# A change to a kernel

A Trainium2 kernel in raw Bass. Each change is traced through the code before it is run; then its result is given, and at the end why.

## The inputs

From the reference program:

~~~python
kernel_name = 'mk_seq_preln_d2_jaxref_r8_f82ad9'
~~~

The reference program's inputs, by name, type and shape:

~~~text
L0_attn_x: float32 [8, 512, 128]
L0_attn_Wq: float32 [128, 128]
L0_attn_bq: float32 [128]
L0_attn_Wk: float32 [128, 128]
L0_attn_bk: float32 [128]
L0_attn_Wv: float32 [128, 128]
L0_attn_bv: float32 [128]
L0_attn_Wr: float32 [128, 512]
L0_attn_br: float32 [512]
L0_attn_Wo: float32 [128, 128]
L0_attn_bo: float32 [128]
L0_ffn_Wr: float32 [8, 128]
L0_ffn_A: float32 [8, 64, 128]
L0_ffn_Bw: float32 [8, 128, 64]
L1_attn_Wq: float32 [128, 128]
L1_attn_bq: float32 [128]
L1_attn_Wk: float32 [128, 128]
L1_attn_bk: float32 [128]
L1_attn_Wv: float32 [128, 128]
L1_attn_bv: float32 [128]
L1_attn_Wo: float32 [128, 128]
L1_attn_bo: float32 [128]
L1_attn_Wd: float32 [64, 64]
L1_attn_bd: float32 [64]
L1_attn_Wg: float32 [64, 128]
L1_attn_bg: float32 [64]
L1_attn_Wgp: float32 [128, 64]
L1_attn_bgp: float32 [128]
L1_ffn_router_w: float32 [128, 8]
L1_ffn_w0_kernel: float32 [8, 128, 688]
L1_ffn_w1_kernel: float32 [8, 128, 688]
L1_ffn_wo_kernel: float32 [8, 688, 128]
~~~

## The kernel

This version passes the check below. Parts that the changes do not touch are left out, as marked.

~~~python
from contextlib import ExitStack
import concourse.bass as bass
from concourse import mybir
F32, F16, BF16, U32 = mybir.dt.float32, mybir.dt.float16, mybir.dt.bfloat16, mybir.dt.uint32
ALU = mybir.AluOpType
ACT = mybir.ActivationFunctionType
AX = mybir.AxisListType
B, S, D = 8, 512, 128
NT = S // 128
H0, DH0, DR = 16, 8, 32
SCALE0 = 1.0 / (DH0 + DR) ** 0.5
K0 = 3 * (DH0 + DR)
E0, R0 = 8, 64
H1, DH1 = 8, 16
SCALE1 = DH1 ** -0.5
K1 = 6 * DH1
TOPK = max(int(S * 0.1), 1)
ROUNDS = -(-TOPK // 8)
RING = 8
WINDOW = 16
AIM = TOPK - 0.5 - WINDOW / 2
Z0 = 1.38
DAMP = 0.65
DENSITY = S * 0.39894228 * 2.718281828 ** (-Z0 * Z0 / 2)
TI = H1 * NT
GRP = TI // 4
TIE = 2.0 ** -20
G2 = H1 * H1
STREAM = 3
E1, FH = 8, 688
FC = -(-FH // 128)
FL = FH - 128 * (FC - 1)
HALF = FC // 2 * 128
CAP = (int(2.0 * S / E1) + 3) // 4 * 4
SLOTS = E1 * CAP
EPS = 1e-5
LEAD = 19
ATTEND0, AFTER0, MIX0, PROJ1, AHEAD = 1, 191.5, 205.5, 222.5, 256.5
RANK, RANKED, ATTEND1, AFTER1, ROUTE, EXPERTS = 3, 112.8, 130.8, 197.4, 211.4, 242.5
PARTS1 = PROJ1 + 26
LINKS, RANK_COST, MAX_COST = 12, 6.1, 1.3
BEHIND, BEHIND_RANK = 0.83, 2.3
QPARTS, KPARTS = (0, 0, 0, 1, 1, 2), (0, 1, 2, 0, 1, 0)
class Signal:
    def __init__(self, sem):
        self.sem, self.count = sem, 0
    def one(self):
        self.count += 1
        return 1
    def dma(self):
        self.count += 16
        return 16
def timed(steps, costs, begin, end):
    out, at = [], 0
    for what, cost in zip(steps, costs):
        out.append((begin + (end - begin) * at / sum(costs), *what))
        at += cost
    return out
def attention_steps(heads, maxima):
    out, done, before = [], 0, None
    def run_ahead(n):
        nonlocal done
        for _ in range(min(n, heads * NT - done) if maxima else 0):
            out.append(("max", done, 0, 0))
            done += 1
            if done % 16 == 0:
                out.append(("maxrow", done // 16 - 1, 0, 0))
# ... lines 68 to 89 left out
    def counts(r, g):
        return [("count", r, i) for i in range(g * GRP, (g + 1) * GRP)] + [("next", r, g)] * (r == 0)
# ... lines 92 to 101 left out
def interleave(*halves):
    heads = [[next(h), n, h] for n, h in enumerate(halves)]
    while heads:
        head = min(heads, key=lambda x: (x[0], x[1]))
        place = next(head[2], None)
        if place is None:
            heads.remove(head)
        else:
            assert place >= head[0]
            head[0] = place
def two_layers(nc, a, out):
    STEPS0 = timed(*attention_steps(H0, True), ATTEND0, AFTER0)
    STEPS1 = timed(*attention_steps(H1, False), ATTEND1, AFTER1)
    STEPS_RANK = timed(*rank_steps(), RANK, RANKED - 8)
    ranks = [at for at, what, *_ in STEPS_RANK if what == "rank"]
    LINK = (ranks[1] - ranks[0]) / LINKS
    with ExitStack() as ctx:
        def sb(name, shape, dt=F32):
            return ctx.enter_context(nc.sbuf_tensor(name, shape, dt))
        signals = []
        def signal(name):
            signals.append(Signal(ctx.enter_context(nc.semaphore(name))))
            return signals[-1]
        parts0_dram = nc.dram_tensor("parts0", (2, 2 + NT, 128, S), F16, kind="Internal").ap()
        parts1_dram = nc.dram_tensor("parts1", (2, 3, 128, S), BF16, kind="Internal").ap()
        ones0_dram = nc.dram_tensor("ones0", (H0, S), F16, kind="Internal").ap()
        ones1_dram = nc.dram_tensor("ones1", (6 * H1 * NT, 128), BF16, kind="Internal").ap()
# ... lines 129 to 156 left out
        def halves(name, shape, dt=F32):
            return [sb(f"{name}_{n}", shape, dt) for n in range(2)]
        xin = sb("xin", [128, NT, D])
# ... lines 160 to 246 left out
        PS = ctx.enter_context(nc.psum_tensor("PS", [128, 8, 512], F32))
        def both(name):
            return [signal(f"{name}_{n}") for n in range(3)]
# ... lines 250 to 259 left out
        x_loaded = signal("x_loaded")
        var_ready = both("var_ready")
        rstd_ready = both("rstd_ready")
        xn_ready = both("xn_ready")
# ... lines 264 to 269 left out
        v0_ready = signal("v0_ready")
        parts0_out = signal("parts0_out")
        stack0 = signal("stack0")
# ... lines 273 to 286 left out
        xsum_ready = both("xsum_ready")
# ... lines 288 to 310 left out
        var_psum = signal("var_psum")
        var1_ready = signal("var1_ready")
# ... lines 313 to 358 left out
        out_ready = signal("out_ready")
        of_a_turn = range(arrived.sem.num, out_ready.sem.num + 1)
        def turn_over(engine, name):
            engine.drain().then_inc(arrived.sem, 1)
            engine.wait_ge(go[name].sem, 1)
            engine.sem_clear(go[name].sem)
        def turns(engine, ahead, front, back, end):
            def turn(*halves):
                for s in signals:
                    s.count = 0
                interleave(*halves)
                end()
            turn(ahead(0, False))
            turn(front(0, False), ahead(1, True))
            with engine.Fori(1, B - 1) as n:
                turn(front(n, True), back(n - 1), ahead(n + 1, True))
            turn(front(B - 1, True), back(B - 2))
            turn(back(B - 1))
        block = ctx.enter_context(nc.Block())
        def bank(i, n=1):
            return PS[:, i:i + n, :].rearrange("p b f -> p (b f)")
        def turned(i):
            return PS[:, i, :].rearrange("p (t c) -> p t c", t=4)
        @block.sync
        def _(sp):
# ... lines 384 to 393 left out
                (wo1[:], a["L1_attn_Wo"]), (bias1[:, 0:1], a["L1_attn_bq"]), (bias1[:, 1:2], a["L1_attn_bk"]),
                (bv1[:], a["L1_attn_bv"]), (bo1[:], a["L1_attn_bo"].broadcast_to([128, D])),
                (bd1[0:G2, :], a["L1_attn_bd"]), (bd1[G2:, :], a["L1_attn_bd"]),
                (wg1[:], a["L1_attn_Wg"]), (bg1[:], a["L1_attn_bg"]),
                (wgp1[:], a["L1_attn_Wgp"]), (bgp1[:], a["L1_attn_bgp"]),
                (router[:], a["L1_ffn_router_w"]),
            ]
            for dst, src in loads:
                sp.dma_start(dst, src).then_inc(w_ready.sem, w_ready.dma())
            sp.wait_ge(zero_ready.sem, 2)
            sp.wait_ge(pool_step.sem, 2)
            for h in range(2):
                sp.dma_start(wd1[h * G2:(h + 1) * G2, h * G2:(h + 1) * G2], a["L1_attn_Wd"]
                             ).then_inc(w_ready.sem, w_ready.dma())
            sp.dma_start(ones0_dram, onesrow0[:]).then_inc(ones_ready.sem, ones_ready.dma())
            for h in range(2):
                sp.dma_start(ones1_dram[3 * H1 * NT * h:3 * H1 * NT * (h + 1), :], ones_bf[0:3 * H1 * NT, :]
                             ).then_inc(ones_ready.sem, ones_ready.dma())
            sp.wait_ge(ones_ready.sem, 16 * 3)
            sp.sem_inc(out_stored.sem, 16)
            def ahead(b, after_front):
                yield 5
                if after_front:
                    sp.wait_ge(xsum_ready[0].sem, NT)
                sp.dma_start(xin[:], a["L0_attn_x"][b].rearrange("(t p) d -> p t d", p=128)
                             ).then_inc(x_loaded.sem, x_loaded.dma())
                yield AHEAD + 25
                sp.wait_ge(hi0.sem, 2 + NT)
                sp.dma_start(parts0_dram[0].rearrange("i p t -> p i t"), dense0[:, 0, :, :]
                             ).then_inc(parts0_out.sem, parts0_out.dma())
                yield AHEAD + 27
                sp.wait_ge(lo0.sem, 2 + NT)
                sp.dma_start(parts0_dram[1].rearrange("i p t -> p i t"), dense0[:, 1, :, :]
                             ).then_inc(parts0_out.sem, parts0_out.dma())
                yield AHEAD + 30
                if after_front:
                    sp.wait_ge(var_psum.sem, 1)
                sp.wait_ge(parts0_out.sem, parts0_out.count)
                for blk, (qp, kp) in enumerate(((0, 0), (0, 1), (1, 0))):
                    for dst, part, own in ((q0s, qp, 0), (k0s, kp, 1)):
                        sp.dma_start(dst[DR * blk:DR * (blk + 1), :, :],
                                     parts0_dram[part, 2:].rearrange("i (h j) t -> j (i h) t", j=DR)
                                     ).then_inc(stack0.sem, stack0.dma())
                        sp.dma_start(dst[3 * DR + DH0 * blk:3 * DR + DH0 * (blk + 1), :, :],
                                     parts0_dram[part, own].rearrange("(h j) t -> j h t", j=DH0)
                                     ).then_inc(stack0.sem, stack0.dma())
                sp.dma_start(k0s[K0:K0 + 1, :, :], ones0_dram.rearrange("(o h) t -> o h t", o=1)
                             ).then_inc(stack0.sem, stack0.dma())
                sp.wait_ge(stack0.sem, stack0.count)
            def front(b, paired):
                for at, what, g, kt, i, to in STEPS0:
                    if what == "maxrow":
                        yield at + BEHIND
                        sp.wait_ge(max_negated.sem, g + 1)
                        sp.dma_start(q0s[K0:K0 + 1, 4 * g:4 * g + 4, :].rearrange("o h (t q) -> o (h t) q", q=128),
                                     nmax0[:, g, :]).then_inc(max_row.sem, max_row.dma())
                yield PARTS1
                sp.wait_ge(parts1_ready.sem, 2)
                sp.dma_start(parts1_dram.rearrange("w i p t -> p w i t"), dense1[:]
                             ).then_inc(parts1_out.sem, parts1_out.dma())
                yield PARTS1 + 2
                sp.wait_ge(parts1_out.sem, parts1_out.count)
                if paired:
                    sp.wait_ge(o_turned[1].sem, 1)
                for w, dst, order in ((0, q1s, QPARTS), (1, k1s, KPARTS)):
                    for blk, part in enumerate(order):
                        sp.dma_start(dst[DH1 * blk:DH1 * (blk + 1), :, :],
                                     parts1_dram[w, part].rearrange("(h j) t -> j h t", j=DH1)
                                     ).then_inc(stack1.sem, stack1.dma())
                sp.dma_start(k1s[K1:K1 + 6, :, :], ones1_dram.rearrange("(a h c) f -> a h (c f)", a=6, h=H1)
                             ).then_inc(stack1.sem, stack1.dma())
                sp.wait_ge(stack1.sem, stack1.count)
            def back(b):
                def load_expert(e):
                    ready, slot = stream[e % STREAM], e % STREAM
                    for dst, src in (
                            (w0[:, slot, 0:FH], a["L1_ffn_w0_kernel"][e]), (w1[:, slot, 0:FH], a["L1_ffn_w1_kernel"][e]),
                            (wo[:, slot, 0:FC - 1, :], a["L1_ffn_wo_kernel"][e, 0:128 * (FC - 1), :]
                             .rearrange("(c h) m -> h c m", h=128)),
                            (wo[0:FL, slot, FC - 1, :], a["L1_ffn_wo_kernel"][e, 128 * (FC - 1):, :])):
                        sp.dma_start(dst, src).then_inc(ready.sem, ready.dma())
                yield 4
                sp.wait_ge(out_stored.sem, 16)
                sp.sem_clear(out_stored.sem)
                yield 8
                for e in range(STREAM):
                    load_expert(e)
                yield RANKED + 6
                for part in range(3):
                    sp.wait_ge(edge_split.sem, part + 1)
                    for w in range(2):
                        row = K1 + 3 * w + part
                        sp.dma_start(q1s[row:row + 1, :, :].rearrange("o h (t q) -> o (h t) q", q=128),
                                     edge_parts[32 * w:32 * w + 32, part, :]
                                     ).then_inc(edge_rows.sem, edge_rows.dma())
                for e in range(E1 - STREAM):
                    yield EXPERTS + 6 * e + 8.5
                    sp.wait_ge(ye_psum.sem, e + 1)
                    load_expert(e + STREAM)
                yield EXPERTS + 6 * E1 + 6
                sp.wait_ge(out_ready.sem, 1)
                sp.dma_start(out[b].rearrange("(t p) d -> p t d", p=128), xres[1][:]
                             ).then_inc(out_stored.sem, out_stored.dma())
            turns(sp, ahead, front, back, lambda: turn_over(sp, "sp"))
            sp.wait_ge(out_stored.sem, 16)
        @block.gpsimd
        def _(pool):
            pool.memset(ident[:], 0.0).then_inc(pool_step.sem, 1)
            pool.memset(ones_bf[:], 1.0).then_inc(pool_step.sem, 1)
            pool.memset(head_ones[:], 1.0).then_inc(pool_step.sem, 1)
# ... lines 504 to 512 left out
            pool.iota(iota_w[:], [[1, WINDOW]], base=1, channel_multiplier=0,
                      allow_small_or_imprecise_dtypes=True).then_inc(const_ready.sem, 1)
            pool.memset(ones_f[:], 1.0).then_inc(const_ready.sem, 1)
            pool.memset(half[:], 0.5).then_inc(const_ready.sem, 1)
# ... lines 517 to 522 left out
            pool.iota(iota8[:], [[1, E1]], base=0, channel_multiplier=0,
                      allow_small_or_imprecise_dtypes=True).then_inc(const_ready.sem, 1)
            pool.iota(iotas[:], [[1, SLOTS]], base=0, channel_multiplier=0,
                      allow_small_or_imprecise_dtypes=True).then_inc(const_ready.sem, 1)
            pool.memset(mhalf[:], -0.5).then_inc(const_ready.sem, 1)
            pool.wait_ge(const_ready.sem, CONSTS)
            pool.wait_ge(w_ready.sem, W_LOADS)
            def inverse_root(p, k):
                pool.wait_ge(var_ready[p].sem, k + 1)
                pool.tensor_tensor(rstd[p][:], veps[p][:], mhalf[:], ALU.pow
                                   ).then_inc(rstd_ready[p].sem, rstd_ready[p].one())
            def ahead(b, after_front):
                yield AHEAD + 2
                inverse_root(2, 0)
            def front(b, paired):
                yield 2
                for t in range(NT):
                    pool.tensor_tensor(xsum[0][:, t, :], xin[:, t, :], bo0[:], ALU.add
                                       ).then_inc(xsum_ready[0].sem, xsum_ready[0].one())
                yield AFTER0 + 6
                inverse_root(0, 0)
                yield AFTER0 + 8
                pool.wait_ge(xn_ready[0].sem, 1)
                pool.tensor_tensor(xsum[0][:], xres[0][:], xn[0][:], ALU.add
                                   ).then_inc(xsum_ready[0].sem, xsum_ready[0].one())
                yield PROJ1 - 5
                inverse_root(0, 1)
                yield PROJ1 + 24
                pool.wait_ge(var1_ready.sem, 1)
                if paired:
                    pool.wait_ge(edges_ready.sem, 1)
                pool.tensor_tensor(sdev[:], rowvar[:], half[:], ALU.pow).then_inc(sdev_ready.sem, sdev_ready.one())
            def back(b):
                yield 1
                for t in range(NT):
                    pool.tensor_tensor(xsum[1][:, t, :], xres[0][:, t, :], bo1[:], ALU.add
                                       ).then_inc(xsum_ready[1].sem, xsum_ready[1].one())
                yield ROUTE + 2
                inverse_root(1, 0)
            turns(pool, ahead, front, back, lambda: turn_over(pool, "pool"))
        @block.tensor
        def _(pe):
            pe.wait_ge(w_ready.sem, W_LOADS)
            pe.wait_ge(const_ready.sem, CONSTS)
            pe.wait_ge(zero_ready.sem, ZEROS)
            for e in range(E0):
                mm = pe.matmul(turned(e // 4)[:, e % 4, :], xeT[0:R0, e * D:(e + 1) * D], ye[0:R0, e, :],
                               start=True, stop=True)
            mm.then_inc(ex0_psum.sem, 1)
            pe.wait_ge(ex0_ready.sem, 1)
            def turn(src, ready, to):
                for t in range(NT):
                    mm = pe.transpose(turned(to)[:, t, :], src[:, t, :], ident[:])
                mm.then_inc(ready.sem, ready.one())
            def by_tokens(to, lhsT, rhs, ready):
                for t in range(NT):
                    mm = pe.matmul(turned(to)[:, t, :], lhsT[:, t * 128:(t + 1) * 128], rhs, start=True, stop=True)
                mm.then_inc(ready.sem, ready.one())
            def turn_averages(p, g, to):
                pe.wait_ge(av_copied[p].sem, g + 1)
                for t in range(NT):
                    mm = pe.transpose(turned(to)[:, t, :], avs[p][:, t * 128:(t + 1) * 128], ident[:])
                mm.then_inc(av_turned[p].sem, av_turned[p].one())
            def ahead(b, after_front):
                yield AHEAD + 6
                if after_front:
                    pe.wait_ge(var1_ready.sem, 1)
                pe.wait_ge(xn_ready[2].sem, 1)
                turn(xn[2], xnT_psum[2], 0)
                ws = [wq0[:], wk0[:]] + [wr0[:, c * 128:(c + 1) * 128] for c in range(NT)]
                for i, w in enumerate(ws):
                    yield AHEAD + 10 + 2 * i
                    pe.wait_ge(xnT_ready[2].sem, 1)
                    if i >= 4:
                        pe.wait_ge(lo0.sem, i - 3)
                    pe.matmul(bank(i % 4), w, xnT[2][:], start=True, stop=True).then_inc(proj0.sem, proj0.one())
                yield AHEAD + 10 + 2 * len(ws)
                pe.wait_ge(lo0.sem, len(ws) - 3)
                by_tokens(len(ws) % 4, xnT[2], wv0[:], proj0)
            def front(b, paired):
                w, free = 0, {}
                for at, what, g, kt, i, to in STEPS0:
                    yield at
                    for n in to:
                        if n in free:
                            pe.wait_ge(free[n][0].sem, free[n][1])
                    if what == "max":
                        h, qt = divmod(g, NT)
                        pe.matmul(bank(to[0]), q0s[0:K0, h, qt * 128:(qt + 1) * 128], k0s[0:K0, h, :],
                                  start=True, stop=True).then_inc(tile_ready.sem, tile_ready.one())
                        free[to[0]] = (tile_maxed, g + 1)
                    elif what == "maxrow":
# ... lines 615 to 618 left out
                    elif what == "score":
# ... lines 620 to 622 left out
                        pe.matmul(bank(to[0]), k0s[0:K0 + 1, h, kt * 128:(kt + 1) * 128],
                                  q0s[0:K0 + 1, h, :], start=True, stop=True).then_inc(score0.sem, score0.one())
                        w += 1
                        free[to[0]] = (prob0, w)
# ... lines 627 to 645 left out
                yield AFTER0 + 8
                pe.wait_ge(xn_ready[0].sem, 1)
                turn(xn[0], xnT_psum[0], 0)
                yield AFTER0 + 10
# ... lines 650 to 656 left out
                yield PROJ1 - 3
                pe.wait_ge(xn_ready[0].sem, 2)
                turn(xn[0], xnT_psum[0], 0)
                yield PROJ1
                pe.wait_ge(xnT_ready[0].sem, 2)
                pe.matmul(bank(1), wk1[:], xnT[0][:], start=True, stop=True).then_inc(proj1.sem, proj1.one())
                pe.matmul(bank(0), wq1[:], xnT[0][:], start=True, stop=True).then_inc(proj1.sem, proj1.one())
                by_tokens(2, xnT[0], wv1[:], proj1)
                yield PROJ1 + 3
# ... lines 666 to 689 left out
                for t in range(NT):
                    mm = pe.matmul(PS[:, 1, t * H1:(t + 1) * H1], qgram[:, t * 128:(t + 1) * 128], head_ones[:],
                                   start=True, stop=True)
                mm.then_inc(var_psum.sem, var_psum.one())
            def back(b):
                def score_rows(i, to):
                    h, qt = divmod(i, NT)
                    return pe.matmul(bank(to), q1s[0:K1, h, qt * 128:(qt + 1) * 128], k1s[0:K1, h, :],
                                     start=True, stop=True)
# ... lines 699 to 718 left out
                with pe.If(pe.value_load(odd_bits[0:1, 2:3]) > 0):
                    for half_of in range(2):
                        word = pe.value_load(odd_bits[0:1, half_of:half_of + 1])
                        with pe.If(word > 0):
                            with pe.Fori(0, TI // 2) as i:
                                with pe.If(((word >> i) & 1) > 0):
                                    pe.matmul(bank(4),
                                              q1tiles[0:K1, bass.ds(half_of * (TI // 2) * 128 + i * 128, 128)],
                                              k1tiles[0:K1, bass.ds(half_of * (H1 // 2) * S + ((i >> 2) & 3) * S, S)],
                                              start=True, stop=True).then_inc(redo_tile.sem, 1)
                                    pe.wait_ge(redo_read.sem, 1)
                                    pe.sem_clear(redo_read.sem)
# ... lines 731 to 738 left out
                for at, what, g, kt, i, to in STEPS1:
# ... lines 740 to 742 left out
                    if what == "score":
# ... lines 744 to 746 left out
                        pe.matmul(bank(4 + to[0]), k1s[0:K1 + 3, h, kt * 128:(kt + 1) * 128],
                                  q1s[0:K1 + 3, h, :], start=True, stop=True).then_inc(shift1.sem, shift1.one())
                        if to[1] in free:
                            pe.wait_ge(free[to[1]][0].sem, free[to[1]][1])
                        pe.matmul(bank(4 + to[1]), k1s[0:K1 + 6, h, kt * 128:(kt + 1) * 128],
                                  q1s[0:K1 + 6, h, :], start=True, stop=True).then_inc(above1.sem, above1.one())
                        w += 1
                        free[to[0]], free[to[1]] = (exp1, w), (prob1, w)
# ... lines 755 to 770 left out
                pe.wait_ge(oT_ready[1].sem, 1)
                pe.matmul(bank(4), wd1[:], oT[1][:], start=True, stop=True).then_inc(dist_psum.sem, dist_psum.one())
                yield AFTER1 + 6
                pe.wait_ge(mix_ready.sem, 1)
                by_tokens(5, mixT, wo1[:], y_psum[1])
                yield ROUTE + 5
                pe.wait_ge(xn_ready[1].sem, 1)
                turn(xn[1], xnT_psum[1], 6)
                yield ROUTE + 7
# ... lines 780 to 813 left out
                def down(e):
                    pe.wait_ge(hid_ready.sem, 2 * e + 2)
                    for c in range(FC):
                        n = 128 if c < FC - 1 else FL
                        mm = pe.matmul(PS[:, 7, 0:D], hid[0:n, e % 2, c, :],
                                       wo[0:n, e % STREAM, c, :], start=(c == 0), stop=(c == FC - 1))
                    mm.then_inc(ye_psum.sem, ye_psum.one())
                for u in range(2 * E1):
# ... lines 822 to 825 left out
                    for weights, freed, ready, to in ((w0, gelu_ready, up_psum, at), (w1, hid_ready, gate_up, at + 1)):
# ... lines 827 to 830 left out
                        for c in range(FC // 2):
                            cc = (u % 2) * HALF + c * 128
                            mm = pe.matmul(PS[:, to, c * 128:(c + 1) * 128], weights[:, e % STREAM, cc:cc + 128],
                                           xeT[:, e * CAP:(e + 1) * CAP], start=True, stop=True)
                        mm.then_inc(ready.sem, ready.one())
                    if u % 2 == 0 and e >= 1:
                        yield EXPERTS + 3 * u + 2.5
                        down(e - 1)
                yield EXPERTS + 6 * E1 + 2.5
                down(E1 - 1)
                yield EXPERTS + 6 * E1 + 4
                pe.wait_ge(ye_ready.sem, E1)
                for t in range(NT):
                    for e in range(E1):
                        mm = pe.matmul(turned(4)[:, t, :], combT[:, e, t * 128:(t + 1) * 128], ye[:, e, :],
                                       start=(e == 0), stop=(e == E1 - 1))
                mm.then_inc(y_psum[1].sem, y_psum[1].one())
            turns(pe, ahead, front, back, lambda: turn_over(pe, "pe"))
        @block.scalar
        def _(act):
            act.wait_ge(w_ready.sem, W_LOADS)
            act.wait_ge(ex0_psum.sem, 1)
            act.activation(expert0[:].rearrange("p e h -> p (e h)"), bank(0, 2), ACT.Identity
                           ).then_inc(ex0_ready.sem, 1)
            def ahead(b, after_front):
                yield AHEAD + 8
                act.wait_ge(xnT_psum[2].sem, 1)
                act.activation(xnT[2][:], bank(0), ACT.Identity).then_inc(xnT_ready[2].sem, xnT_ready[2].one())
                for i in range(2 + NT):
                    yield AHEAD + 11 + 2 * i
                    act.wait_ge(proj0.sem, i + 1)
                    act.activation(dense0[:, 0, i, :], bank(i % 4), ACT.Identity, bias=bias0[:, i:i + 1]
                                   ).then_inc(hi0.sem, hi0.one())
                yield AHEAD + 11 + 2 * (2 + NT)
                act.wait_ge(proj0.sem, 3 + NT)
                act.activation(vaug0[:, :, :, 0:DH0], turned((2 + NT) % 4).rearrange("p t (h d) -> p t h d", h=H0),
                               ACT.Identity).then_inc(v0_ready.sem, v0_ready.one())
            def front(b, paired):
                def evacuate_turned(k):
                    act.wait_ge(xnT_psum[0].sem, k + 1)
                    act.activation(xnT[0][:], bank(0), ACT.Identity).then_inc(xnT_ready[0].sem, xnT_ready[0].one())
                w = 0
                for at, what, g, kt, i, to in STEPS0:
                    yield at + BEHIND
                    if what == "maxrow":
                        act.wait_ge(max_psum.sem, g + 1)
                        act.activation(nmax0[:, g, :], PS[0:16, to[0], 0:128], ACT.Identity, scale=-1.0
                                       ).then_inc(max_negated.sem, max_negated.one())
                    elif what == "score":
                        act.wait_ge(score0.sem, w + 1)
                        if w >= RING:
                            act.wait_ge(weighed0.sem, (w - RING) // 4 + 1)
                        act.activation(probs0[:, w % RING, :], bank(to[0]), ACT.Exp, scale=SCALE0
                                       ).then_inc(prob0.sem, prob0.one())
                        w += 1
                    elif what == "evacuate":
                        act.wait_ge(weighed0.sem, NT * (g + 1))
                        if g >= 1:
                            act.wait_ge(av_turned[0].sem, g)
                        act.activation(avs[0][:], bank(3), ACT.Identity
                                       ).then_inc(av_copied[0].sem, av_copied[0].one())
                yield AFTER0 + 2
                act.wait_ge(o_turned[0].sem, 1)
                act.activation(oT[0][:], bank(0), ACT.Identity, bias=bv0[:, 0:1]
                               ).then_inc(oT_ready[0].sem, oT_ready[0].one())
                yield AFTER0 + 9
                evacuate_turned(0)
                yield MIX0 + 1
                act.wait_ge(gate_max.sem, 1)
                act.activation(small[:, 8:16], PS[:, 0, 0:E0], ACT.Exp, bias=small[:, 16:17]
                               ).then_inc(gate_exp.sem, gate_exp.one())
                yield PROJ1 - 1
                evacuate_turned(1)
                for w in (1, 0):
                    yield PROJ1 + 2 - w
                    act.wait_ge(proj1.sem, 2 - w)
                    act.activation(full1[:, w, :], bank(w), ACT.Identity, bias=bias1[:, w:w + 1]
                                   ).then_inc(full1_ready.sem, full1_ready.one())
                yield PROJ1 + 3
                act.wait_ge(proj1.sem, 3)
                if paired:
                    act.wait_ge(vaug1_ready.sem, 1)
                act.activation(vfull[:].rearrange("p t d -> p (t d)"), bank(2), ACT.Identity
                               ).then_inc(full1_ready.sem, full1_ready.one())
                yield PROJ1 + 5
                act.wait_ge(g64_psum.sem, 1)
                act.activation(g64[:, 0:1], PS[0:G2, 3, 0:1], ACT.Exp, bias=bg1[:, 0:1], scale=-1.0 / S
                               ).then_inc(g64_exp.sem, g64_exp.one())
                yield PROJ1 + 9
                act.wait_ge(k_turned.sem, 1)
                act.activation(ktok[:].rearrange("p t c -> p (t c)"), bank(1), ACT.Identity
                               ).then_inc(ktok_ready.sem, ktok_ready.one())
            def back(b):
                yield 2
                act.activation(vaug1[:, :, :, 0:DH1], vfull[:].rearrange("p t (h d) -> p t h d", h=H1), ACT.Identity
# ... lines 926 to 981 left out
                def copy_ye(e):
                    act.wait_ge(ye_psum.sem, e + 1)
                    act.activation(ye[:, e, :], PS[:, 7, 0:D], ACT.Identity
                                   ).then_inc(ye_ready.sem, ye_ready.one())
                for u in range(2 * E1):
                    yield EXPERTS + 3 * u + 1
                    e = u // 2
                    act.wait_ge(up_psum.sem, u + 1)
# ... lines 990 to 993 left out
                                   ).then_inc(gelu_ready.sem, gelu_ready.one())
                    if u % 2 == 0 and e >= 1:
                        yield EXPERTS + 3 * u + 2.5
                        copy_ye(e - 1)
                yield EXPERTS + 6 * E1 + 3
                copy_ye(E1 - 1)
            turns(act, ahead, front, back, lambda: turn_over(act, "act"))
        @block.vector
        def _(dve):
            dve.memset(wd1[:], 0.0).then_inc(zero_ready.sem, 1)
            dve.memset(onesrow0[:], 1.0).then_inc(zero_ready.sem, 1)
            dve.memset(w0[:, :, FH:], 0.0).then_inc(zero_ready.sem, 1)
            dve.memset(w1[:, :, FH:], 0.0).then_inc(zero_ready.sem, 1)
# ... lines 1007 to 1009 left out
            dve.memset(vaug1[:, :, :, DH1:DH1 + 1], 1.0).then_inc(zero_ready.sem, 1)
            dve.wait_ge(w_ready.sem, W_LOADS)
            dve.tensor_scalar(bg1[:], bg1[:], -1.0, None, ALU.mult).then_inc(zero_ready.sem, 1)
            dve.wait_ge(const_ready.sem, CONSTS)
            def step(ins):
                ins.then_inc(dve_step.sem, dve_step.one())
                dve.wait_ge(dve_step.sem, dve_step.count)
            def loose(ins):
                ins.then_inc(dve_step.sem, dve_step.one())
            def settle():
                dve.wait_ge(dve_step.sem, dve_step.count)
            def variance(p, x):
                settle()
                for t in range(NT):
                    loose(dve.bn_stats(stats[p][:, t, :], x[:, t, :]))
                settle()
                for t in range(NT):
                    loose(dve.bn_aggr(mv[p][:, t, :], stats[p][:, t, :]))
                settle()
                dve.tensor_scalar(veps[p][:], mv[p][:, :, 1], EPS, None, ALU.add
                                  ).then_inc(var_ready[p].sem, var_ready[p].one())
            def standardise(p, x):
                dve.wait_ge(rstd_ready[p].sem, xn_ready[p].count + 1)
                for t in range(NT):
                    ins = dve.tensor_scalar(xn[p][:, t, :], x[:, t, :], mv[p][:, t, 0:1], rstd[p][:, t:t + 1],
                                            ALU.subtract, ALU.mult)
                ins.then_inc(xn_ready[p].sem, xn_ready[p].one())
            def add_residual(p, summed, at):
                dve.wait_ge(xsum_ready[p].sem, summed)
                dve.wait_ge(y_psum[p].sem, xres_ready[p].count + 1)
                dve.tensor_tensor(xres[p][:].rearrange("p t d -> p (t d)"), bank(at),
                                  xsum[p][:].rearrange("p t d -> p (t d)"), ALU.add
                                  ).then_inc(xres_ready[p].sem, xres_ready[p].one())
                dve.wait_ge(xres_ready[p].sem, xres_ready[p].count)
            def normalise(p, g, per, at):
                dve.wait_ge(av_turned[p].sem, g + 1)
                av = PS[:, at, :].rearrange("p (t i c) -> p t i c", t=NT, i=4)
                step(dve.reciprocal(rec[p][:], av[:, :, :, per]))
                o = otok[p][:, :, 4 * g * per:4 * (g + 1) * per].rearrange("p t (i c) -> p t i c", i=4)
                dve.tensor_tensor(o, av[:, :, :, 0:per], rec[p][:].unsqueeze(3).broadcast_to([128, NT, 4, per]),
                                  ALU.mult).then_inc(normed[p].sem, normed[p].one())
            def ahead(b, after_front):
                yield AHEAD
                dve.wait_ge(x_loaded.sem, 16)
                variance(2, xin)
                yield AHEAD + 4
                standardise(2, xin)
                for i in range(2 + NT):
                    yield AHEAD + 12 + 2 * i
                    dve.wait_ge(hi0.sem, i + 1)
                    dve.scalar_tensor_tensor(dense0[:, 1, i, :], bank(i % 4), bias0[:, i:i + 1], dense0[:, 0, i, :],
                                             ALU.add, ALU.subtract).then_inc(lo0.sem, lo0.one())
            def front(b, paired):
                for at, what, g, kt, i, to in STEPS0:
                    yield at + 2 * BEHIND
                    if what == "max":
                        dve.wait_ge(tile_ready.sem, g + 1)
                        dve.tensor_reduce(mx0[:, g:g + 1], bank(to[0]), AX.X, ALU.max
                                          ).then_inc(tile_maxed.sem, tile_maxed.one())
                    elif what == "norm":
                        normalise(0, g, DH0, to[0])
                yield AFTER0 + 5
                if paired:
                    dve.wait_ge(xsum_ready[1].sem, NT)
                add_residual(0, NT, 1)
                variance(0, xres[0])
                yield AFTER0 + 7
                standardise(0, xres[0])
                yield AFTER0 + 9.5
                dve.wait_ge(xnT_ready[0].sem, 1)
                dve.tensor_copy(gate_in[:], xnT[0][:, 0:1].broadcast_to([D, 128])
                                ).then_inc(gate_row.sem, gate_row.one())
                yield MIX0
                dve.wait_ge(gate_psum.sem, 1)
                step(dve.tensor_copy(small[:, 0:8], PS[:, 0, 0:E0]))
# ... lines 1085 to 1150 left out
                yield PROJ1 + 23
                dve.wait_ge(var_psum.sem, 1)
                dve.tensor_scalar(rowvar[:].rearrange("p (h t) -> p h t", h=H1),
                                  PS[:, 1, 0:TI].rearrange("p (t h) -> p h t", h=H1), 1.0 / S, 1e-30,
                                  ALU.mult, ALU.max).then_inc(var1_ready.sem, var1_ready.one())
            def back(b):
                def group(x, g):
                    return x[:, g * GRP:(g + 1) * GRP]
                def negate(r, part):
                    dve.tensor_scalar(part(ntrial[:, r, :]), part(trial[:, r, :]), -1.0, None, ALU.mult
                                      ).then_inc(trial_ready.sem, trial_ready.one())
                    dve.wait_ge(trial_ready.sem, trial_ready.count)
                def first_trial():
                    step(dve.tensor_scalar(trial[:, 0, :], sdev[:], Z0, None, ALU.mult))
                    negate(0, lambda x: x)
                def second_trial(g, done):
                    dve.wait_ge(counted.sem, done)
                    off, move = (group(tmp32[:, j, :], g) for j in range(2))
                    step(dve.tensor_scalar(off, group(signs[:, 0, :], g), 0.5, S / 2 - AIM, ALU.mult, ALU.add))
                    step(dve.scalar_tensor_tensor(move, off, DAMP / DENSITY, group(sdev[:], g), ALU.mult, ALU.mult))
                    step(dve.tensor_tensor(group(trial[:, 1, :], g), group(trial[:, 0, :], g), move, ALU.add))
                    negate(1, lambda x: group(x, g))
                def rank_pair(i, at):
                    pair, last = (i, i + 1), {}
                    def used(j, ins):
                        loose(ins)
                        last[j] = dve_step.count
# ... lines 1178 to 1275 left out
                dve.tensor_copy(edge_parts[:, 0, :], rows).then_inc(edge_split.sem, edge_split.one())
                dve.wait_ge(edge_split.sem, edge_split.count)
                step(dve.tensor_tensor(edge_rest[:], rows, edge_parts[:, 0, :], ALU.subtract))
                dve.tensor_copy(edge_parts[:, 1, :], edge_rest[:]).then_inc(edge_split.sem, edge_split.one())
                dve.wait_ge(edge_split.sem, edge_split.count)
                dve.tensor_tensor(edge_parts[:, 2, :], edge_rest[:], edge_parts[:, 1, :], ALU.subtract
                                  ).then_inc(edge_split.sem, edge_split.one())
# ... lines 1283 to 1307 left out
                def wide(x):
                    return x.unsqueeze(2).broadcast_to([128, NT, E1])
                def tt(o, x, y, op):
                    step(dve.tensor_tensor(o, x, y, op))
# ... lines 1312 to 1357 left out
                for t in range(NT):
# ... lines 1359 to 1366 left out
                    dve.tensor_tensor(cm, cm, comb2, ALU.add).then_inc(comb_ready.sem, comb_ready.one())
                    dve.wait_ge(comb_ready.sem, comb_ready.count)
                    if t >= 1:
                        dve.wait_ge(disp_used.sem, t)
                    dve.tensor_scalar(disp, cm, 0.0, None, ALU.not_equal
                                      ).then_inc(disp_ready.sem, disp_ready.one())
                for u in range(2 * E1):
                    yield EXPERTS + 3 * u + 2
                    dve.wait_ge(gelu_ready.sem, u + 1)
                    dve.wait_ge(gate_up.sem, u + 1)
                    h = hid[:, (u // 2) % 2, :, :].rearrange("p c s -> p (c s)")[:, (u % 2) * HALF:(u % 2 + 1) * HALF]
                    dve.tensor_tensor(h, PS[:, 5 + 2 * (u % 2), 0:HALF], h, ALU.mult
                                      ).then_inc(hid_ready.sem, hid_ready.one())
                yield EXPERTS + 6 * E1 + 5
                dve.wait_ge(y_psum[1].sem, 2)
                dve.tensor_tensor(xres[1][:].rearrange("p t d -> p (t d)"), bank(4),
                                  xres[1][:].rearrange("p t d -> p (t d)"), ALU.add
                                  ).then_inc(out_ready.sem, out_ready.one())
            def end():
                dve.drain()
                dve.wait_ge(arrived.sem, len(go))
                dve.sem_clear(of_a_turn)
                for g in go.values():
                    dve.sem_inc(g.sem, 1)
            turns(dve, ahead, front, back, end)
W_LOADS = 16 * 30
ZEROS = 9
CONSTS = 9 + TI // 2
_T = ("L0_ffn_Wr", "L1_attn_Wq", "L1_attn_Wk", "L1_attn_Wv", "L1_attn_Wo", "L1_attn_Wd", "L1_attn_Wg", "L1_attn_Wgp")
_COLS = ("L0_attn_bq", "L0_attn_bk", "L0_attn_bv", "L1_attn_bq", "L1_attn_bk", "L1_attn_bv",
         "L1_attn_bd", "L1_attn_bg", "L1_attn_bgp")
_ROWS = ("L0_attn_bo", "L1_attn_bo")
def build(nc, arrays):
    a = {n: nc.dram_tensor(f"in_{n}", x.shape, mybir.dt.from_np(x.dtype), kind="ExternalInput").ap()
         for n, x in arrays.items()}
    out = nc.dram_tensor("out", (B, S, D), F32, kind="ExternalOutput").ap()
    two_layers(nc, a, out)
# ... lines 1404 to 1426 left out
~~~

## The check

Each version is built for the chip and then run in the instruction-level simulator with its race detector on. The run must end, and the outputs must be finite and agree with the reference within bounds. A version can fail by a data race, a semaphore race, a deadlock, NaN or inf, wrong values, a read of memory that it has not written, or a refusal by the build. The simulator fills memory that was never written with NaN and refuses most reads of bytes that still belong to an earlier tile.

## Change 1, to the kernel above

~~~diff
--- before.py
+++ after.py
@@ -35,8 +35,8 @@
 SLOTS = E1 * CAP
 EPS = 1e-5
 LEAD = 19
-ATTEND0, AFTER0, MIX0, PROJ1, AHEAD = 1, 191.5, 205.5, 222.5, 256.5
-RANK, RANKED, ATTEND1, AFTER1, ROUTE, EXPERTS = 3, 112.8, 130.8, 197.4, 211.4, 242.5
+PROJ0, ATTEND0, AFTER0, MIX0, PROJ1 = 14, 92, 186, 200, 217
+RANK, RANKED, ATTEND1, AFTER1, ROUTE, EXPERTS = 3, 118, 136, 176, 190, 221
 PARTS1 = PROJ1 + 26
 LINKS, RANK_COST, MAX_COST = 12, 6.1, 1.3
 BEHIND, BEHIND_RANK = 0.83, 2.3
@@ -362,17 +362,16 @@
             engine.drain().then_inc(arrived.sem, 1)
             engine.wait_ge(go[name].sem, 1)
             engine.sem_clear(go[name].sem)
-        def turns(engine, ahead, front, back, end):
+        def turns(engine, front, back, end):
             def turn(*halves):
                 for s in signals:
                     s.count = 0
                 interleave(*halves)
                 end()
-            turn(ahead(0, False))
-            turn(front(0, False), ahead(1, True))
+            turn(front(0, False, True))
             with engine.Fori(1, B - 1) as n:
-                turn(front(n, True), back(n - 1), ahead(n + 1, True))
-            turn(front(B - 1, True), back(B - 2))
+                turn(front(n, True, True), back(n - 1))
+            turn(front(B - 1, True, False), back(B - 2))
             turn(back(B - 1))
         block = ctx.enter_context(nc.Block())
         def bank(i, n=1):
@@ -411,23 +410,21 @@
                              ).then_inc(ones_ready.sem, ones_ready.dma())
             sp.wait_ge(ones_ready.sem, 16 * 3)
             sp.sem_inc(out_stored.sem, 16)
-            def ahead(b, after_front):
-                yield 5
-                if after_front:
-                    sp.wait_ge(xsum_ready[0].sem, NT)
+            def load_x(b):
                 sp.dma_start(xin[:], a["L0_attn_x"][b].rearrange("(t p) d -> p t d", p=128)
                              ).then_inc(x_loaded.sem, x_loaded.dma())
-                yield AHEAD + 25
+            load_x(0)
+            sp.wait_ge(x_loaded.sem, 16)
+            def front(b, paired, more):
+                yield PROJ0 + 22
                 sp.wait_ge(hi0.sem, 2 + NT)
                 sp.dma_start(parts0_dram[0].rearrange("i p t -> p i t"), dense0[:, 0, :, :]
                              ).then_inc(parts0_out.sem, parts0_out.dma())
-                yield AHEAD + 27
+                yield PROJ0 + 24
                 sp.wait_ge(lo0.sem, 2 + NT)
                 sp.dma_start(parts0_dram[1].rearrange("i p t -> p i t"), dense0[:, 1, :, :]
                              ).then_inc(parts0_out.sem, parts0_out.dma())
-                yield AHEAD + 30
-                if after_front:
-                    sp.wait_ge(var_psum.sem, 1)
+                yield PROJ0 + 27
                 sp.wait_ge(parts0_out.sem, parts0_out.count)
                 for blk, (qp, kp) in enumerate(((0, 0), (0, 1), (1, 0))):
                     for dst, part, own in ((q0s, qp, 0), (k0s, kp, 1)):
@@ -439,8 +436,11 @@
                                      ).then_inc(stack0.sem, stack0.dma())
                 sp.dma_start(k0s[K0:K0 + 1, :, :], ones0_dram.rearrange("(o h) t -> o h t", o=1)
                              ).then_inc(stack0.sem, stack0.dma())
-                sp.wait_ge(stack0.sem, stack0.count)
-            def front(b, paired):
+                yield PROJ0 + 30
+                if more:
+                    sp.wait_ge(xsum_ready[0].sem, NT)
+                    sp.wait_ge(xn_ready[2].sem, 1)
+                    load_x(b + 1)
                 for at, what, g, kt, i, to in STEPS0:
                     if what == "maxrow":
                         yield at + BEHIND
@@ -463,6 +463,8 @@
                 sp.dma_start(k1s[K1:K1 + 6, :, :], ones1_dram.rearrange("(a h c) f -> a h (c f)", a=6, h=H1)
                              ).then_inc(stack1.sem, stack1.dma())
                 sp.wait_ge(stack1.sem, stack1.count)
+                if more:
+                    sp.wait_ge(x_loaded.sem, x_loaded.count)
             def back(b):
                 def load_expert(e):
                     ready, slot = stream[e % STREAM], e % STREAM
@@ -475,7 +477,7 @@
                 yield 4
                 sp.wait_ge(out_stored.sem, 16)
                 sp.sem_clear(out_stored.sem)
-                yield 8
+                yield PROJ0 + 32
                 for e in range(STREAM):
                     load_expert(e)
                 yield RANKED + 6
@@ -494,7 +496,7 @@
                 sp.wait_ge(out_ready.sem, 1)
                 sp.dma_start(out[b].rearrange("(t p) d -> p t d", p=128), xres[1][:]
                              ).then_inc(out_stored.sem, out_stored.dma())
-            turns(sp, ahead, front, back, lambda: turn_over(sp, "sp"))
+            turns(sp, front, back, lambda: turn_over(sp, "sp"))
             sp.wait_ge(out_stored.sem, 16)
         @block.gpsimd
         def _(pool):
@@ -531,11 +533,10 @@
                 pool.wait_ge(var_ready[p].sem, k + 1)
                 pool.tensor_tensor(rstd[p][:], veps[p][:], mhalf[:], ALU.pow
                                    ).then_inc(rstd_ready[p].sem, rstd_ready[p].one())
-            def ahead(b, after_front):
-                yield AHEAD + 2
+            def front(b, paired, more):
+                yield PROJ0 + 2
                 inverse_root(2, 0)
-            def front(b, paired):
-                yield 2
+                yield PROJ0 + 3
                 for t in range(NT):
                     pool.tensor_tensor(xsum[0][:, t, :], xin[:, t, :], bo0[:], ALU.add
                                        ).then_inc(xsum_ready[0].sem, xsum_ready[0].one())
@@ -559,7 +560,7 @@
                                        ).then_inc(xsum_ready[1].sem, xsum_ready[1].one())
                 yield ROUTE + 2
                 inverse_root(1, 0)
-            turns(pool, ahead, front, back, lambda: turn_over(pool, "pool"))
+            turns(pool, front, back, lambda: turn_over(pool, "pool"))
         @block.tensor
         def _(pe):
             pe.wait_ge(w_ready.sem, W_LOADS)
@@ -583,23 +584,23 @@
                 for t in range(NT):
                     mm = pe.transpose(turned(to)[:, t, :], avs[p][:, t * 128:(t + 1) * 128], ident[:])
                 mm.then_inc(av_turned[p].sem, av_turned[p].one())
-            def ahead(b, after_front):
-                yield AHEAD + 6
-                if after_front:
-                    pe.wait_ge(var1_ready.sem, 1)
+            def front(b, paired, more):
+                yield PROJ0 + 6
                 pe.wait_ge(xn_ready[2].sem, 1)
                 turn(xn[2], xnT_psum[2], 0)
                 ws = [wq0[:], wk0[:]] + [wr0[:, c * 128:(c + 1) * 128] for c in range(NT)]
                 for i, w in enumerate(ws):
-                    yield AHEAD + 10 + 2 * i
+                    yield PROJ0 + 8 + 2 * i
                     pe.wait_ge(xnT_ready[2].sem, 1)
                     if i >= 4:
                         pe.wait_ge(lo0.sem, i - 3)
                     pe.matmul(bank(i % 4), w, xnT[2][:], start=True, stop=True).then_inc(proj0.sem, proj0.one())
-                yield AHEAD + 10 + 2 * len(ws)
+                yield PROJ0 + 8 + 2 * len(ws)
                 pe.wait_ge(lo0.sem, len(ws) - 3)
                 by_tokens(len(ws) % 4, xnT[2], wv0[:], proj0)
-            def front(b, paired):
+                yield ATTEND0
+                pe.wait_ge(stack0.sem, 16 * 13)
+                pe.wait_ge(v0_ready.sem, 1)
                 w, free = 0, {}
                 for at, what, g, kt, i, to in STEPS0:
                     yield at
@@ -845,27 +846,26 @@
                         mm = pe.matmul(turned(4)[:, t, :], combT[:, e, t * 128:(t + 1) * 128], ye[:, e, :],
                                        start=(e == 0), stop=(e == E1 - 1))
                 mm.then_inc(y_psum[1].sem, y_psum[1].one())
-            turns(pe, ahead, front, back, lambda: turn_over(pe, "pe"))
+            turns(pe, front, back, lambda: turn_over(pe, "pe"))
         @block.scalar
         def _(act):
             act.wait_ge(w_ready.sem, W_LOADS)
             act.wait_ge(ex0_psum.sem, 1)
             act.activation(expert0[:].rearrange("p e h -> p (e h)"), bank(0, 2), ACT.Identity
                            ).then_inc(ex0_ready.sem, 1)
-            def ahead(b, after_front):
-                yield AHEAD + 8
+            def front(b, paired, more):
+                yield PROJ0 + 7
                 act.wait_ge(xnT_psum[2].sem, 1)
                 act.activation(xnT[2][:], bank(0), ACT.Identity).then_inc(xnT_ready[2].sem, xnT_ready[2].one())
                 for i in range(2 + NT):
-                    yield AHEAD + 11 + 2 * i
+                    yield PROJ0 + 9 + 2 * i
                     act.wait_ge(proj0.sem, i + 1)
                     act.activation(dense0[:, 0, i, :], bank(i % 4), ACT.Identity, bias=bias0[:, i:i + 1]
                                    ).then_inc(hi0.sem, hi0.one())
-                yield AHEAD + 11 + 2 * (2 + NT)
+                yield PROJ0 + 9 + 2 * (2 + NT)
                 act.wait_ge(proj0.sem, 3 + NT)
                 act.activation(vaug0[:, :, :, 0:DH0], turned((2 + NT) % 4).rearrange("p t (h d) -> p t h d", h=H0),
                                ACT.Identity).then_inc(v0_ready.sem, v0_ready.one())
-            def front(b, paired):
                 def evacuate_turned(k):
                     act.wait_ge(xnT_psum[0].sem, k + 1)
                     act.activation(xnT[0][:], bank(0), ACT.Identity).then_inc(xnT_ready[0].sem, xnT_ready[0].one())
@@ -997,7 +997,7 @@
                         copy_ye(e - 1)
                 yield EXPERTS + 6 * E1 + 3
                 copy_ye(E1 - 1)
-            turns(act, ahead, front, back, lambda: turn_over(act, "act"))
+            turns(act, front, back, lambda: turn_over(act, "act"))
         @block.vector
         def _(dve):
             dve.memset(wd1[:], 0.0).then_inc(zero_ready.sem, 1)
@@ -1048,18 +1048,16 @@
                 o = otok[p][:, :, 4 * g * per:4 * (g + 1) * per].rearrange("p t (i c) -> p t i c", i=4)
                 dve.tensor_tensor(o, av[:, :, :, 0:per], rec[p][:].unsqueeze(3).broadcast_to([128, NT, 4, per]),
                                   ALU.mult).then_inc(normed[p].sem, normed[p].one())
-            def ahead(b, after_front):
-                yield AHEAD
-                dve.wait_ge(x_loaded.sem, 16)
+            def front(b, paired, more):
+                yield PROJ0
                 variance(2, xin)
-                yield AHEAD + 4
+                yield PROJ0 + 4
                 standardise(2, xin)
                 for i in range(2 + NT):
-                    yield AHEAD + 12 + 2 * i
+                    yield PROJ0 + 10 + 2 * i
                     dve.wait_ge(hi0.sem, i + 1)
                     dve.scalar_tensor_tensor(dense0[:, 1, i, :], bank(i % 4), bias0[:, i:i + 1], dense0[:, 0, i, :],
                                              ALU.add, ALU.subtract).then_inc(lo0.sem, lo0.one())
-            def front(b, paired):
                 for at, what, g, kt, i, to in STEPS0:
                     yield at + 2 * BEHIND
                     if what == "max":
@@ -1388,7 +1386,7 @@
                 dve.sem_clear(of_a_turn)
                 for g in go.values():
                     dve.sem_inc(g.sem, 1)
-            turns(dve, ahead, front, back, end)
+            turns(dve, front, back, end)
 W_LOADS = 16 * 30
 ZEROS = 9
 CONSTS = 9 + TI // 2
~~~

### Trace

1. Hunks in diff order:
   - Constants: `AHEAD` goes, `PROJ0` = 14 comes, `ATTEND0` = 92, and later places move.
   - `turns`: the `ahead` turn is dropped. Each front does its own layer-0 projection. Turns are front(0), then front(n) with back(n-1), then back(7).
   - sp: `load_x(0)` moves to the preamble with an sp wait of 16. It touches `xin` and `x_loaded`.
   - sp front: the `parts0` stores and 13 `stack0` loads move in. `load_x(b+1)` follows waits on `xsum_ready[0]` and `xn_ready[2]`. A final wait on `x_loaded` is added. The wait on `stack0` leaves sp.
   - sp back: the first experts load at place 46.
   - pool: `inverse_root(2, 0)`, then `xsum[0]`.
   - pe: projection into banks 0-3, then waits on `stack0` 208 and `v0_ready` 1.
   - act and dve: their projection parts join front. dve loses `dve.wait_ge(x_loaded.sem, 16)`.

2. Places must not decrease within a generator. The sp front yields 36, 38, 41, 44, then maxrow places after 92. The pe projection runs 20, 22 to 32, 34, then 92. act runs 21, 23 to 33, 35. dve runs 14, 18, 24 to 34. pool runs 16, 17, 192. The sp back yields 4, 46, 124, then 221 + 8.5. All rise. The step generators and rank steps are partly left out, so their inner places are not judged.

3. Is 16 * 13 the right `stack0` count? Three blocks, two destinations and two DMAs each make 12, and the ones row makes 13. The total is 208, which pe awaits before the first `q0s` read. A full increment from all 13 DMAs is needed, so no partial mixture satisfies it. sp's removed wait is replaced at the reader, and the turn end follows pe's drain after that wait. This closes.

4. PSUM in the projection: the transposes fill bank 0, act copies it to `xnT[2]`, and pe's first projection waits `xnT_ready[2]` 1. Projections 0-3 use banks 0-3. Projection 4 reuses bank 0 after `lo0` 1, and projection 5 reuses bank 1 after `lo0` 2. dve's low part waits `hi0`, so each bank is read by act and then dve, never both. The values matrix goes to bank 6 % 4 = 2 after `lo0` 3, which covers dense index 2. Attention then starts after `stack0` (reached only after `lo0` 6) and `v0_ready` 1. Banks 0-3 are free by then. The printed back banks are 4-7, so the halves do not meet there.

5. Is `xin` overwritten too soon by `load_x(b + 1)`? `xsum_ready[0]` at 4 covers pool's four reads. `xn_ready[2]` at 1 is attached to the last of dve's four standardising instructions, and the statistics were settled before. Those are the readers of `xin`. The overwrite is ordered after them.

6. Does the reordering of front make a cycle? dve variance feeds `var_ready[2]`, pool gives `rstd_ready[2]`, dve gives `xn_ready[2]`, pe gives `xnT_psum[2]`, act gives `xnT_ready[2]`, pe gives `proj0`, act gives `hi0`, dve gives `lo0`. sp then stores and loads, and pe waits. Pool's `xsum` at 17 needs nothing from sp. The back half on sp waits `out_stored` at place 4, which the previous turn's store or the seed of 16 supplies. No cycle appears in the printed lines.

7. Who orders the first `xin` read after its write? The removed blocks held `dve.wait_ge(x_loaded.sem, 16)`. Now dve's front is `yield PROJ0` then `variance(2, xin)`. That begins with `settle()`, a wait for `dve_step` at count 0 in turn 0, then `bn_stats(stats[p][:, t, :], x[:, t, :])` for t = 0. dve's earlier waits are `w_ready` at 480 and `const_ready` at CONSTS = 25. `w_ready` counts weight loads, not `x_loaded`.

8. On sp the order is: weight loads, two `wd1` loads, three ones DMAs, `sp.wait_ge(ones_ready.sem, 16 * 3)`, `sp.sem_inc(out_stored.sem, 16)`, `load_x(0)`, and sp's own wait of 16. That wait holds only sp. The first cross-engine barrier, with `arrived` and `go`, comes at the end of turn 0. Nothing sp does after the load gates dve before `bn_stats`: `zero_ready`, `pool_step` and `w_ready` all precede it.

9. Concretely, 480 on `w_ready` can be reached while the ones DMAs are still in flight. dve may then enter turn 0 and read `xin` before sp has even issued its load. The Trainium skill's DMA page puts about 2 us of fixed cost on one DMA, mostly the write receipt, and says landed data is known only from its full semaphore count. sp must complete the ones DMAs and then the x load. Pool's `xsum[0]` reads come later, but they inherit order only from dve's `var_ready`, which carries no edge from the load either. The DMA write of `xin` and the dve reads are unordered.

10. Do later turns share this? For turn 1 onward sp should wait `x_loaded` before `turn_over`, and the barrier passes that to dve. In turn 0 there is another flaw. The preamble leaves the semaphore at 16, then `turn` resets the Python count to 0. `load_x(1)` makes the count 16, while the hardware value goes from 16 to 32. The final `sp.wait_ge(x_loaded.sem, x_loaded.count)` waits for 16, which the old load already supplied. So this wait does not by itself order load 1's increments before dve's `sem_clear(of_a_turn)`, nor its data before turn 1. This presumes `x_loaded` lies in the cleared range; the line creating `arrived` is left out. After a clear, later turns count from 0 correctly.

11. Ranking: the preamble load against dve's first `bn_stats` is met at the very start, before any turn end. Its missing order holds on every schedule. If the read comes first, it also sees NaN fill, so NaN or a never-written read could be the report instead. The expected first failure is an unordered access pair on `xin`.

Verdict before the run: it fails with a data race (chance of passing: 5 in 100).

### Result

The version read memory that it had not written, or went out of bounds.

~~~text
RuntimeError: Attempt to read data for sbuf tensor xin (id: 40) accessed memory that's uninitialized
~~~

## Trying a fix

Steps 7 to 9 found it: the uninitialized read of `xin` is dve's first `bn_stats`, unordered after `load_x(0)`. Every reader already waits for `W_LOADS`, so counting the load there supplies the order. It also leaves `x_loaded` at 0, curing step 10's stale 16.

~~~diff
--- before.py
+++ after.py
@@ -414,6 +414,6 @@
                 sp.dma_start(xin[:], a["L0_attn_x"][b].rearrange("(t p) d -> p t d", p=128)
                              ).then_inc(x_loaded.sem, x_loaded.dma())
-            load_x(0)
-            sp.wait_ge(x_loaded.sem, 16)
+            sp.dma_start(xin[:], a["L0_attn_x"][0].rearrange("(t p) d -> p t d", p=128)
+                         ).then_inc(w_ready.sem, w_ready.dma())
             def front(b, paired, more):
                 yield PROJ0 + 22
@@ -1388,5 +1388,5 @@
                     dve.sem_inc(g.sem, 1)
             turns(dve, front, back, end)
-W_LOADS = 16 * 30
+W_LOADS = 16 * 31
 ZEROS = 9
 CONSTS = 9 + TI // 2
~~~

The full count of 496 on `w_ready` needs the `xin` load, and dve and pool both wait for it before turn 0. The waits that sp makes before this load do not need 496, so no cycle appears. `load_x(1)` now raises `x_loaded` from 0 to 16, and the last wait of sp's front counts it. The risk is a left-out use of `w_ready`, or a fault of the new schedule that the first message hid. Chance of passing: 82 in 100.

The patched version passed the check.

The run confirms that, with the first `xin` load counted to 496 on `w_ready`, the version passes; the patched version was not run on a chip. It cures the fault and keeps the change. It orders slightly more than the fault needs: pe's and act's setup on `expert0` now waits for `xin` too, though neither reads it there. No run tested alone whether the stale 16 on `x_loaded` would have failed.

## Why change 1 failed

The deciding rule comes from the Trainium skill's architecture and DMA pages: engines synchronize only through semaphores, and data is known to have landed only at the full count. Before the change `dve.wait_ge(x_loaded.sem, 16)` in `ahead` protected these reads. A chip would be exposed too: it could take statistics of whatever SBUF held (not run).

The trace in hindsight. Steps 7 to 9 reached the true cause; step 11 chose the wrong report. It ranked "an unordered access pair on `xin`" first and left the never-written read as an alternative, without asking whether any write to those bytes would come before the read. Step 9 had the material: the load sits behind the ones DMAs and their wait, while `w_ready` can reach 480 before that wait ends, and this is the first write of `xin` in the program. The read was likely to find unwritten memory, which the stated check refuses.

The stale 16, in step 10, follows from the printed code but was not reached in the run. The patched version does not have it, because its preamble load no longer increments `x_loaded`.

To carry over. When a load moves to the preamble and the consumer's wait is dropped, check that each first consumer is ordered after the load's full count, by its own wait or through an engine that waited. A wait on the issuing engine orders another engine only once that engine waits, directly or through others, for something the issuing engine signals afterwards; here nothing of that kind stands before dve's first `bn_stats`. If it is the buffer's first write, compare what precedes the load with what gates the read, to judge whether the read meets unwritten memory.
